# A change to a kernel

A Trainium2 kernel in raw Bass. Each change is traced through the code before it is run; then its result is given, and at the end why.

## The inputs

From the reference program:

~~~python
kernel_name = 'mk_adj_ffn_d1_adj_256_fb2ed0'
~~~

The reference program's inputs, by name, type and shape:

~~~text
x: float32 [64, 256, 256]
adj: float32 [64, 256, 256]
L0_gnn_epsilon: float32 []
L0_gnn_W1: float32 [256, 1024]
L0_gnn_b1: float32 [1024]
L0_gnn_rms_weight: float32 [1024]
L0_gnn_W2: float32 [1024, 256]
L0_gnn_b2: float32 [256]
L0_ffn_Wt: float32 [1024, 256]
L0_ffn_bt: float32 [1024]
L0_ffn_sl_cvx: float32 [1024, 8]
L0_ffn_of_cvx: float32 [1024, 8]
L0_ffn_sl_ccv: float32 [1024, 8]
L0_ffn_of_ccv: float32 [1024, 8]
L0_ffn_alpha: float32 [1024]
L0_ffn_Wc: float32 [256, 1024]
L0_ffn_bc: float32 [1024]
L0_ffn_Wg: float32 [256, 1024]
L0_ffn_bg: float32 [1024]
L0_ffn_Wd: float32 [1024, 256]
L0_ffn_bd: float32 [256]
~~~

## The kernel

This version passes the check below. Parts that the changes do not touch are left out, as marked.

~~~python
from contextlib import ExitStack
import concourse.bass as bass
from concourse import mybir
P = 128
F32 = mybir.dt.float32
BF16 = mybir.dt.bfloat16
ALU = mybir.AluOpType
ACT = mybir.ActivationFunctionType
ds = bass.ds
LN_EPS = 1e-5
RMS_EPS = 1e-6
UNIT = 32
# ... lines 13 to 18 stand in the diff
    if n > 4:
        with eng.Fori(1, n // 2 - 1) as h:
            body(h * 2, h, 0)
            body(h * 2 + 1, h, 1)
    body(n - 2, n // 2 - 1, 0)
    body(n - 1, n // 2 - 1, 1)
def early(i):
    return isinstance(i, int) and i < 2
class Shared:
    def __init__(self, nc, ctx, io):
        self.nc, self.io = nc, io
        self.B, self.N, self.D = io["x"].shape
        self.F = io["L0_gnn_W1"].shape[1]
        self.T = self.B * self.N
        self.FT, self.DH = self.F // P, self.D // P
        self.NT = self.T // P
        self.NP = io["L0_ffn_sl_cvx"].shape[1]
        def sb(name, shape, dt=F32):
            return ctx.enter_context(nc.sbuf_tensor(name, shape, dt))
        def dram(name, shape, dt=F32):
            return nc.dram_tensor(name, shape, dt, kind="Internal").ap()
        T, D, F, FT, NT, NP = self.T, self.D, self.F, self.FT, self.NT, self.NP
# ... lines 41 to 50 stand in the diff
        self.eps = sb("eps", [P, 1])
        self.coef = sb("coef", [P, 4, FT, NP])
        self.b2, self.bd = sb("b2", [P, D]), sb("bd", [P, D])
        self.mv = sb("mv", [P, NT, 2])
        self.rstd = sb("rstd", [P, NT])
        self.nt = sb("newton", [P, 2, NT])
    def hold_weights(self, ctx):
        self.wt = ctx.enter_context(self.nc.sbuf_tensor("wt", [P, self.FT, self.D + 1], F32))
        self.cut = ctx.enter_context(self.nc.sbuf_tensor("cut", [P, self.FT, self.D // 2], F32))
def newton_rsqrt(dve, sh, n, var, root, done, at):
    y, z = sh
    dve.reciprocal(y, root).then_inc(done, 1)
    dve.wait_ge(done, at + 1)
    dve.tensor_tensor(z, y, y, ALU.mult).then_inc(done, 1)
    dve.wait_ge(done, at + 2)
    dve.tensor_tensor(z, z, var, ALU.mult).then_inc(done, 1)
    dve.wait_ge(done, at + 3)
    dve.tensor_scalar(z, z, -0.5, 1.5, ALU.mult, ALU.add).then_inc(done, 1)
    dve.wait_ge(done, at + 4)
    dve.tensor_tensor(n, y, z, ALU.mult).then_inc(done, 1)
    dve.wait_ge(done, at + 5)
    return at + 5
def stage_prepare(s):
    nc, io = s.nc, s.io
    D, F, FT, DH = s.D, s.F, s.FT, s.DH
    with ExitStack() as ctx:
        def sb(name, shape, dt=F32):
            return ctx.enter_context(nc.sbuf_tensor(name, shape, dt))
        def sem(name):
            return ctx.enter_context(nc.semaphore(name))
        NQ = D // 2
        C3 = DH + 1
        dwf = sb("p_dw", [P, FT, D + NQ])
        part = sb("p_part", [P, PARTS, C3, F], BF16)
        rest = sb("p_rest", [P, C3, F])
        sig = sb("p_sig", [P, 2, FT])
        psw = ctx.enter_context(nc.psum_tensor("p_psw", [P, C3, F], F32))
        ld, ldw = sem("p_ld"), sem("p_ldw")
        w_done, turned, part_done, rest_done = sem("p_w"), sem("p_turned"), sem("p_part_s"), sem("p_rest_s")
        sig_done, coef_done, ws_out = sem("p_sig_s"), sem("p_coef_s"), sem("p_ws_out")
        cut_done = sem("p_cut_s")
        NLOAD = 14
        with nc.Block() as block:
            @block.sync
            def _(sp):
                sp.dma_start(s.wt[:, :, 0:D], io["L0_ffn_Wt"].rearrange("(c p) d -> p c d", p=P)).then_inc(ldw, 16)
                sp.dma_start(s.ident[:], io["ident"]).then_inc(ldw, 16)
                with nc.allow_non_contiguous_dma("vectors of f, one value a partition"):
                    sp.dma_start(s.bt[:], io["L0_ffn_bt"].rearrange("(c p) -> p c", p=P)).then_inc(ldw, 16)
                    for dst, name in ((s.b1, "L0_gnn_b1"), (s.rw, "L0_gnn_rms_weight"), (s.bc, "L0_ffn_bc"),
                                      (s.bg, "L0_ffn_bg"), (s.al, "L0_ffn_alpha")):
                        sp.dma_start(dst[:], io[name].rearrange("(c p) -> p c", p=P)).then_inc(ld, 16)
                for n, name in enumerate(("sl_cvx", "of_cvx", "sl_ccv", "of_ccv")):
                    sp.dma_start(s.coef[:, n], io[f"L0_ffn_{name}"].rearrange("(c p) n -> p c n", p=P)).then_inc(ld, 16)
                sp.dma_start(s.b2[:], io["L0_gnn_b2"].partition_broadcast(P)).then_inc(ld, 16)
                sp.dma_start(s.bd[:], io["L0_ffn_bd"].partition_broadcast(P)).then_inc(ld, 16)
                sp.dma_start(s.eps[:], io["L0_gnn_epsilon"].partition_broadcast(P)).then_inc(ld, 16)
                sp.wait_ge(part_done, 3)
                for m in range(PARTS):
                    for g in range(2):
# ... lines 111 to 114 left out
                        sp.dma_start(s.ws_d[m, g, FT // 2 * D:], part[0:UNIT, m, 0, g * P:(g + 1) * P]).then_inc(ws_out, 16)
# ... lines 116 to 122 left out
            def _(pool):
                pool.memset(s.wt[:, :, D:D + 1], 0.0).then_inc(w_done, 1)
# ... lines 125 to 142 left out
            def _(dve):
                dve.wait_ge(ldw, 48)
                dve.wait_ge(w_done, 1)
                for f in range(FT):
                    dve.tensor_scalar(s.wt[:, f, 0:D], s.wt[:, f, 0:D], s.bt[:, f:f + 1], None,
                                      ALU.add).then_inc(w_done, 1)
# ... lines 149 to 155 left out
                dve.tensor_copy(dwf[:, :, D + NQ - 1:D + NQ], s.wt[:, :, D - 3:D - 2]).then_inc(w_done, 1)
                dve.tensor_tensor(s.cut[:, :, 0:NQ - 1], s.wt[:, :, 2:D:2], s.wt[:, :, 1:D - 1:2],
                                  ALU.subtract).then_inc(cut_done, 1)
                dve.tensor_copy(s.cut[:, :, NQ - 1:NQ], s.wt[:, :, D - 1:D]).then_inc(cut_done, 1)
# ... lines 160 to 169 left out
def stage_gnn(s):
    nc, io = s.nc, s.io
    D, F, FT, DH, N = s.D, s.F, s.FT, s.DH, s.N
# ... lines 173 to 175 left out
    W = TT * P
    NI = s.T // W
    with ExitStack() as ctx:
        def sb(name, shape, dt=F32):
            return ctx.enter_context(nc.sbuf_tensor(name, shape, dt))
        def ps(name, shape):
            return ctx.enter_context(nc.psum_tensor(name, shape, F32))
        def sem(name):
            return ctx.enter_context(nc.semaphore(name))
# ... lines 185 to 213 left out
        ld_w = sem("g_ld_w")
        ld_x, ld_a = [sem("g_ldx0"), sem("g_ldx1")], [sem("g_lda0"), sem("g_lda1")]
        ones_done, xn_done, xb_done = sem("g_ones_s"), sem("g_xn_s"), sem("g_xb_s")
        t_ready, diag_in, side_in = sem("g_t_ready"), sem("g_diag_in"), sem("g_side_in")
        a_ready, agg_done = sem("g_a_ready"), sem("g_agg_s")
        h_ready, h_done, sq_done, sqa_done = sem("g_h_ready"), sem("g_h_s"), sem("g_sq_s"), sem("g_sqa_s")
        ss_ready, root_done, rs_done = sem("g_ss"), sem("g_root_s"), sem("g_rs_s")
        v_done, silu_done = sem("g_v_s"), sem("g_silu")
        y_ready, x1_done, stat_done = sem("g_y"), sem("g_x1_s"), sem("g_stat_s")
        stats_taken = sem("g_stats_taken")
        xst_done, xst_taken, xroot_done = sem("g_xst"), sem("g_xst_taken"), sem("g_xroot_s")
        x1_out = [sem("g_out0"), sem("g_out1")]
# ... lines 226 to 229 left out
        XST = 2 * TT + 6
        RS_STEPS = 6
        def is0(i):
            return isinstance(i, int) and i == 0
        with nc.Block() as block:
            @block.sync
            def _(sp):
                def store(i, par):
                    sp.wait_ge(x1_done, i + 1)
                    sp.dma_start(ov[:, ds(i * TT, TT), :], x1[:, par]).then_inc(x1_out[par], 16)
                def load_x(i, par):
                    sp.dma_start(xin[:, par], xv[:, ds(i * TT, TT), :]).then_inc(ld_x[par], 16)
                def load_adj(i, par):
                    sp.dma_start(adj[:, par], av[:, ds(i * TT, TT), :]).then_inc(ld_a[par], 16)
# ... lines 244 to 252 left out
                for par in range(2):
                    load_x(par, par)
                    load_adj(par, par)
                    if par == 0:
                        sp.dma_start(w1[:], io["L0_gnn_W1"].rearrange("(c p) f -> p c f", p=P)).then_inc(ld_w, 16)
                        sp.dma_start(w2[:], io["L0_gnn_W2"].rearrange("(c p) d -> p c d", p=P)).then_inc(ld_w, 16)
# ... lines 259 to 264 left out
            def _(pool):
                pool.memset(ones[:], 1.0).then_inc(ones_done, 1)
                b2 = s.b2[:].unsqueeze(1).to_broadcast([P, TT, D])
                def step(i, hh, par):
                    for f in range(1, FT):
                        pool.wait_ge(sq_done, i * FT + f + 1)
                        if f == 1:
                            if not is0(i):
                                pool.wait_ge(ss_ready, i)
                            pool.tensor_tensor(sqa[:], sq[:, 0], sq[:, 1], ALU.add).then_inc(sqa_done, 2)
                        else:
                            pool.wait_ge(sqa_done, i * FT + f)
                            pool.tensor_tensor(sqa[:], sqa[:], sq[:, f % 2], ALU.add).then_inc(sqa_done, 1)
# ... lines 278 to 280 left out
                    pool.tensor_tensor(xb[:, par], xin[:, par], b2, ALU.add).then_inc(xb_done, 1)
                steps(pool, NI, step)
            @block.tensor
            def _(pe):
# ... lines 285 to 340 left out
                def step(i, hh, par):
                    last = isinstance(i, int) and i == NI - 1
# ... lines 343 to 357 left out
            def _(act):
# ... lines 359 to 379 left out
                def step(i, hh, par):
                    last = isinstance(i, int) and i == NI - 1
# ... lines 382 to 400 left out
            def _(dve):
                def x_stats(i, hh, par, k):
# ... lines 403 to 413 left out
                    else:
                        dve.wait_ge(xst_done, i * XST + 2 * TT)
                        dve.tensor_scalar(xvar[:], xaggr[:, :, 1], LN_EPS, None, ALU.add).then_inc(xst_done, 1)
                def normalise(i, hh, par):
                    at = i * XST + (2 * TT + 1)
                    dve.wait_ge(xst_done, at)
# ... lines 420 to 444 left out
                def finish(i, hh, par, k):
                    if k == 0:
# ... lines 447 to 449 left out
                        dve.tensor_tensor(x1[:, par], ps_y[:], xb[:, par], ALU.add).then_inc(x1_done, 1)
# ... lines 451 to 459 left out
                    else:
                        dve.wait_ge(stat_done, i * (2 * TT + 1) + 2 * TT + 1)
                        dve.tensor_copy(s.mv[:, ds(i * TT, TT), :], aggr[:]).then_inc(stat_done, 1)
                FINISH = TT + 3
                def step(i, hh, par):
                    last = isinstance(i, int) and i == NI - 1
                    for f in range(FT):
# ... lines 467 to 469 left out
                        dve.tensor_scalar(h[:, par, f], ps_h[:, f % 2], s.b1[:, f:f + 1], None, ALU.add)\
# ... lines 471 to 473 left out
                        if not last and 2 <= f:
                            x_stats(i + 1, hh + par, 1 - par, f - 2)
                    if not last:
# ... lines 477 to 479 left out
                    at = i * RS_STEPS
                    dve.tensor_scalar(var[:], ps_ss, 1.0 / F, RMS_EPS, ALU.mult, ALU.add).then_inc(rs_done, 1)
                    dve.wait_ge(root_done, i + 1)
                    dve.wait_ge(rs_done, at + 1)
                    if not is0(i):
                        dve.wait_ge(v_done, i * 2)
                    newton_rsqrt(dve, (tmp[:, 0], tmp[:, 1]), rs[:], var[:], root[:], rs_done, at + 1)
                    dve.wait_ge(sq_done, (i + 1) * FT)
                    half = FT // 2
                    rb = rs[:].unsqueeze(1).to_broadcast([P, half, W])
# ... lines 490 to 492 left out
                assert FT > FINISH and FT == TT + 4
# ... lines 494 to 497 left out
def stage_norm(s):
    nc = s.nc
    D, DH = s.D, s.DH
    TT = 4
    W = TT * P
    NI = s.T // W
    with ExitStack() as ctx:
        def sb(name, shape, dt=F32):
            return ctx.enter_context(nc.sbuf_tensor(name, shape, dt))
        def sem(name):
            return ctx.enter_context(nc.semaphore(name))
# ... lines 509 to 512 left out
        xT = sb("n_xT", [P, 2, DH, W])
        dxT = sb("n_dxT", [P, 2, DH, W])
        part = sb("n_part", [P, 2, PARTS, DH, W], BF16)
        rest = sb("n_rest", [P, 2, DH, W])
        pst = ctx.enter_context(nc.psum_tensor("n_ps", [P, 2, 2, DH, W], F32))
        ld_x = [sem("n_ldx0"), sem("n_ldx1")]
        out = [sem("n_out0"), sem("n_out1")]
        var_done, root_done, pad_done = sem("n_var"), sem("n_root_s"), sem("n_pad")
        xn_done, dx_done, turned = sem("n_xn_s"), sem("n_dx_s"), sem("n_turned")
        hi_done, mid_done, rest_done, lo_done, xT_done = (
            sem("n_hi"), sem("n_mid"), sem("n_rest_s"), sem("n_lo"), sem("n_xT_s"))
        dxT_done = sem("n_dxT_s")
        xv = s.x1_d.rearrange("(n p) d -> p n d", p=P)
        NOUT = 2 + PARTS
        with nc.Block() as block:
            @block.sync
            def _(sp):
                def store(i, par):
                    sp.wait_ge(lo_done, i + 1)
                    sp.wait_ge(xT_done, i + 1)
# ... lines 533 to 539 stand in the diff
                                     part[:, par, m]).then_inc(out[par], 16)
                def load(i, par):
                    sp.dma_start(xin[:, par], xv[:, ds(i * TT, TT), :]).then_inc(ld_x[par], 16)
                def step(i, h, par):
                    sp.wait_ge(xn_done, (i + 1) * TT)
                    load(i + 2, par)
                    store(i, par)
                load(0, 0)
                load(1, 1)
                steps(sp, NI - 2, step)
                store(NI - 2, 0)
                store(NI - 1, 1)
                for par in range(2):
                    sp.wait_ge(out[par], 16 * NOUT * (NI // 2))
            @block.gpsimd
            def _(pool):
                for par in range(2):
                    pool.memset(xn[:, par, :, D:D + 1], 0.0).then_inc(pad_done, 1)
                pool.wait_ge(pad_done, 2)
# ... lines 559 to 566 left out
            def _(pe):
                def step(i, h, par):
                    for k in range(2):
# ... lines 570 to 576 left out
                        src = xn if k == 0 else dx
                        for t in range(TT):
                            for c in range(DH):
                                mm = pe.transpose(pst[:, par, k, c, t * P:(t + 1) * P],
                                                  src[:, par, t, c * P:(c + 1) * P], s.ident[:])
# ... lines 582 to 584 left out
            def _(act):
                act.wait_ge(var_done, 1)
                act.activation(root[:], s.nt[:, 0], ACT.Sqrt).then_inc(root_done, 1)
                def step(i, h, par):
# ... lines 589 to 593 left out
                    act.activation(dxT[:, par], pst[:, par, 1], ACT.Identity).then_inc(dxT_done, 1)
# ... lines 595 to 599 left out
            def _(dve):
                dve.tensor_scalar(s.nt[:, 0], s.mv[:, :, 1], LN_EPS, None, ALU.add).then_inc(var_done, 1)
# ... lines 602 to 604 left out
                def normalise(i, h, par):
# ... lines 606 to 609 left out
                    for t in range(TT):
                        dve.tensor_scalar(xn[:, par, t, 0:D], xin[:, par, t], s.mv[:, ds(i * TT + t, 1), 0],
                                          s.rstd[:, ds(i * TT + t, 1)], ALU.subtract, ALU.mult)\
                            .then_inc(xn_done, 1)
                normalise(0, 0, 0)
                def step(i, h, par):
                    if not (isinstance(i, int) and i == NI - 1):
                        normalise(i + 1, h + par, 1 - par)
                    dve.wait_ge(hi_done, i + 1)
                    if not early(i):
                        dve.wait_ge(lo_done, i - 1)
                    dve.tensor_tensor(rest[:, par], pst[:, par, 1], part[:, par, 0], ALU.subtract).then_inc(rest_done, 1)
                    dve.wait_ge(mid_done, i + 1)
                    dve.wait_ge(rest_done, i + 1)
                    dve.tensor_tensor(part[:, par, 2], rest[:, par], part[:, par, 1], ALU.subtract).then_inc(lo_done, 1)
                steps(dve, NI, step)
def stage_tropical(s):
    nc, io = s.nc, s.io
# ... lines 628 to 638 stand in the diff
    XR = 8
    X_IN = PARTS * 16
    ROUND = 2 * D
    CHAIN = 2 * NQ
    with ExitStack() as ctx:
        def sb(name, shape, dt=F32):
            return ctx.enter_context(nc.sbuf_tensor(name, shape, dt))
        def sem(name):
            return ctx.enter_context(nc.semaphore(name))
        ax = sb("t_ax", [P, NU, AW], BF16)
        vx = sb("t_vx", [P, NU, VW], BF16)
        awt = [sb(f"t_awt{g}", [P, UNIT, P], BF16) for g in range(2)]
        vwt = [sb(f"t_vwt{g}", [P, 2, UQ, P], BF16) for g in range(2)]
# ... lines 652 to 657 stand in the diff
        ax7_in, ax_in, vx7_in, vx_in = sem("t_ax7_in"), sem("t_ax_in"), sem("t_vx7_in"), sem("t_vx_in")
        awt_in, vwt_in = [sem("t_awt_in0"), sem("t_awt_in1")], [sem("t_vwt_in0"), sem("t_vwt_in1")]
# ... lines 660 to 667 stand in the diff
                def load_ax(a, u):
# ... lines 669 to 680 stand in the diff
                                     s.ws_d[:, g, ds(pair * D + u * UNIT + half * HA, HA), :]).then_inc(awt_in[half], 16)
                def load_vwt(pair, u, side):
                    for g in range(2):
                        sp.dma_start(vwt[g][SEL:ROWS, side], s.wp_d[:, g, ds(pair * NQ + u * UQ, UQ), :])\
                            .then_inc(vwt_in[side], 16)
                def rows(b, n, q):
                    with sp.Fori(0, UQ // XR) as i:
# ... lines 688 to 694 stand in the diff
                    b = sp.snap(a * 2 + e)
                    n = sp.snap(a * (8 * CHAIN) + e * (4 * CHAIN) + v * (2 * UNIT) + (k * NU + h * 4) * (2 * UNIT))
                    pair = sp.snap(e * 2 + k)
                    vpair, u = 2 * k + h, v + h * 4
                    rows(b, n, v * UNIT)
                    load_vwt(vpair, v * 2 + 1, 1)
                    load_awt(pair, u, 1)
                    if opening and h == 0:
                        load_ax(a, NU - 1)
                    else:
                        load_ax(a + e if k else a, u - 1)
                    if opening:
                        load_vx(b, NU - 1)
                    else:
                        load_vx(b + 1 if k and h else b, v * 2 - 1)
                    rows(b, n + UNIT, v * UNIT + UQ)
                    load_vwt(vpair, v * 2 + 2, 0)
                    load_awt(pair, u + 1, 0)
                    load_vx(b + 1 if k and h else b, v * 2)
                for g in range(2):
                    sp.dma_start(awt[g][0:SEL], io["sel"]).then_inc(const_in, 16)
                for u in range(NU - 1):
# ... lines 717 to 721 left out
                with sp.Fori(0, NA) as a:
                    with sp.Fori(0, 2) as e:
                        for k in range(2):
                            for h in range(2):
                                unit(a, e, k, h, 0)
                                with sp.Fori(1, 4) as v:
                                    unit(a, e, k, h, v)
                for half in range(2):
                    sp.wait_ge(awt_in[half], (NA * 4 * NU + 1 - half) * 32)
                    sp.wait_ge(vwt_in[half], (NV * 4 * (NU // 2) + 1 - half) * 32)
                sp.wait_ge(ax7_in, NA * 4 * X_IN)
                sp.wait_ge(ax_in, (NA * 4 + 1) * (NU - 1) * X_IN)
                sp.wait_ge(vx7_in, NV * 4 * X_IN)
                sp.wait_ge(vx_in, (NV * 4 + 1) * (NU - 1) * X_IN)
            @block.gpsimd
            def _(pool):
                for n, x in enumerate((vx, ax)):
# ... lines 739 to 768 stand in the diff
                pe.wait_ge(pad_done, 4)
                def a_pass(j, u, g, begin):
                    for lo in range(0, AW, BANK):
                        hi = min(lo + BANK, AW)
                        mm = pe.matmul(achain[g][:, lo:hi], awt[g][:, j, :], ax[:, u, lo:hi],
                                       start=begin, stop=True, skip_group_check=True)
                    mm.then_inc(a_summed, 1)
                def v_pass(side, q, u, g, begin):
                    for lo in range(0, VW, BANK):
                        hi = min(lo + BANK, VW)
                        mm = pe.matmul(vchain[g][:, lo:hi], vwt[g][:, side, q, :], vx[:, u, lo:hi],
                                       start=begin, stop=True, skip_group_check=True)
                    mm.then_inc(v_summed, 1)
                def unit(a, e, k, h, v):
                    begin = isinstance(v, int)
                    n = pe.snap(a * (4 * ROUND) + e * (2 * ROUND) + k * ROUND + (v + h * 4) * (2 * UNIT))
                    w = pe.snap(a * (4 * NU * 32) + e * (2 * NU * 32) + k * (NU * 32) + (v + h * 4) * 32 + 32)
                    vw = pe.snap(a * (8 * NU * 16) + e * (4 * NU * 16) + k * (2 * NU * 16) + (v + h * 4) * 32 + 32)
                    if begin and h == 0:
                        pe.wait_ge(ax_in, (a * 4 + e * 2 + k) * ((NU - 1) * X_IN) + (NU - 1) * X_IN)
                    else:
                        pe.wait_ge(ax7_in, (a * 4 + e * 2 + k) * X_IN + X_IN)
                    if begin:
                        pe.wait_ge(vx_in, (a * 8 + e * 4 + k * 2 + h) * ((NU - 1) * X_IN) + (NU - 1) * X_IN)
                    for j in range(UNIT):
                        q, vu = j % UQ, j // UQ
                        if begin and j == UQ:
                            pe.wait_ge(vx7_in, (a * 8 + e * 4 + k * 2 + h) * X_IN + X_IN)
                        if j % HA == 0:
                            pe.wait_ge(awt_in[j // HA], w)
                        if q == 0:
                            pe.wait_ge(vwt_in[vu], vw)
                        for g in range(2):
                            pe.wait_ge(a_relued, n + (2 * j + g + 1))
                            a_pass(j, v + h * 4, g, begin and h == 0 and j == 0)
                            pe.wait_ge(v_maxed, n + (2 * j + g + 2 * XR - 1))
                            v_pass(vu, q, v * 2 + vu, g, begin and j == 0)
                with pe.Fori(0, NA) as a:
                    with pe.Fori(0, 2) as e:
                        with pe.Fori(0, 2) as k:
                            for h in range(2):
                                unit(a, e, k, h, 0)
                                with pe.Fori(1, 4) as v:
                                    unit(a, e, k, h, v)
# ... lines 813 to 831 stand in the diff
                    dve.memset(awt[g][SEL:P], 0.0).then_inc(wt_pad, 1)
                    dve.memset(vwt[g][SEL:P], 0.0).then_inc(wt_pad, 1)
                dve.wait_ge(const_in, 32)
                for g in range(2):
                    for side in range(2):
                        dve.tensor_tensor(vwt[g][0:SEL, side], awt[g][0:SEL, 0:UNIT:2, :], awt[g][0:SEL, 1:UNIT:2, :],
                                          ALU.add).then_inc(pick_done, 1)
                dve.sem_inc(v_maxed, 2 * XR)
                def rows(c, p, k, last):
                    n = dve.snap(c * CHAIN + k * (2 * XR))
                    seen = dve.snap(c * (NQ // XR * 16) + k * 16 + 16)
                    for r in range(XR):
                        dve.wait_ge(row_in[r], seen)
                        for g in range(2):
                            dve.wait_ge(v_summed, n + (2 * r + g + 1))
                            cut = s.cut[:, ds(p * 2 + g, 1), ds(k * XR + r, 1)].rearrange("p a b -> p (a b)")
                            chain = vchain[g][:, 0:VW]
                            if last and r == XR - 1:
                                dve.wait_ge(v_out[g], c * 16 + 16)
                                ins = dve.scalar_tensor_tensor(vout[g][:], row[:, r], cut, chain, ALU.add, ALU.max)
                            else:
                                ins = dve.scalar_tensor_tensor(chain, row[:, r], cut, chain, ALU.max, ALU.max)
                            ins.then_inc(v_maxed, 1)
                with dve.Fori(0, NV) as b:
                    with dve.Fori(0, 4) as p:
                        c = b * 4 + p
                        with dve.Fori(0, NQ // XR - 1) as k:
                            rows(c, p, k, False)
                        rows(c, p, NQ // XR - 1, True)
def stage_ffn(s):
    nc, io = s.nc, s.io
    D, F, FT, DH, NP = s.D, s.F, s.FT, s.DH, s.NP
    TT = 8
    W = TT * P
    BANK = 512
    NI = s.T // W
    TR = 4
    GR = 4
    OT = 2
    OQ = TT // OT
    CHAIN = 3
# ... lines 873 to 876 left out
    DV = len(ORDER)
# ... lines 878 to 886 left out
    assert (NP, FT % GR, FT % TR, X0 + 3, DOWN * DOWN_SLOTS) == (8, 0, 0, NP, TT * (FT + 1))
    with ExitStack() as ctx:
        def sb(name, shape, dt=F32):
            return ctx.enter_context(nc.sbuf_tensor(name, shape, dt))
        def ps(name, shape):
            return ctx.enter_context(nc.psum_tensor(name, shape, F32))
        def sem(name):
            return ctx.enter_context(nc.semaphore(name))
        wc, wg = sb("f_wc", [P, DH, F]), sb("f_wg", [P, DH, F])
# ... lines 896 to 899 left out
        diag = sb("f_diag", [P, FT, CHAIN, P])
        xT = sb("f_xT", [P, 2, DH, W])
        x1 = sb("f_x1", [P, TT, D])
        t = sb("f_t", [P, TR, W])
        cl = sb("f_cl", [P, 2, FT, W])
        gate = sb("f_gate", [P, GR, W])
        cvx, ccv = sb("f_cvx", [P, 2, W]), sb("f_ccv", [P, W])
        piece = sb("f_piece", [P, AR, W])
        ps_h = ps("f_ps_h", [P, 2, W])
        ps_o = ps("f_ps_o", [P, 2, OT, D])
        chain = ps("f_chain", [P, W])
        ld_w, ld_wd, tables_done, diag_done = sem("f_ld_w"), sem("f_ld_wd"), sem("f_tables"), sem("f_diag_s")
        ld_xT = [sem("f_ldxT0"), sem("f_ldxT1")]
        ld_x1 = sem("f_ldx1")
        ld_t = [sem(f"f_ldt{r}") for r in range(TR)]
        h_ready, h_read, chain_fresh = sem("f_h_ready"), sem("f_h_read"), sem("f_chain_fresh")
        piece_done, relued, chained, alu_done = sem("f_piece_s"), sem("f_relued"), sem("f_chained"), sem("f_alu")
        o_ready, o_done, out = sem("f_o_ready"), sem("f_o_done"), sem("f_out")
        x1v = s.x1_d.rearrange("(n p) d -> p n d", p=P)
        ov = io["out"].rearrange("b n d -> (b n) d").rearrange("(n p) d -> p n d", p=P)
        xTv = s.xT_d.rearrange("(c p) t -> p c t", p=P)
        AHEAD = 4
        def is0(i):
            return isinstance(i, int) and i == 0
        def is_last(i):
            return isinstance(i, int) and i == NI - 1
        def gelu_read(i, f):
            return i * (2 * FT) + (2 * f + 3 if f % 2 == 0 else 2 * f + 2)
        def done(i, f, name):
            return (i * FT + f) * DV + (FIRST if is0(i) and f == 0 else POS)[name]
        def done_before(i, f, name):
            return done(i, f - 1, name) if f > 0 else done(i - 1, FT - 1, name)
        with nc.Block() as block:
            @block.sync
            def _(sp):
                def load_xT(i, h, par):
                    if not early(i):
                        sp.wait_ge(h_ready, (i - 1) * (2 * FT))
                    sp.dma_start(xT[:, par], xTv[:, :, ds(i * W, W)]).then_inc(ld_xT[par], 16)
                def load_x1(i):
                    if not is0(i):
                        sp.wait_ge(out, i * 16)
                    sp.dma_start(x1[:], x1v[:, ds(i * TT, TT), :]).then_inc(ld_x1, 16)
                def store(i):
                    sp.wait_ge(o_done, (i + 1) * OQ)
                    sp.dma_start(ov[:, ds(i * TT, TT), :], x1[:]).then_inc(out, 16)
                load_xT(0, 0, 0)
                sp.dma_start(wg[:], io["L0_ffn_Wg"].rearrange("(c p) f -> p c f", p=P)).then_inc(ld_w, 16)
                sp.dma_start(wc[:], io["L0_ffn_Wc"].rearrange("(c p) f -> p c f", p=P)).then_inc(ld_w, 16)
                def step(i, h, par):
# ... lines 950 to 956 stand in the diff
                            sp.dma_start(wd[:], io["L0_ffn_Wd"].rearrange("(c p) d -> p c d", p=P)).then_inc(ld_wd, 16)
                        if f == 2 and not early(i):
                            store(i - 2)
                        if f == 3 and not is0(i):
                            load_x1(i - 1)
                steps(sp, NI, step)
                store(NI - 2)
                load_x1(NI - 1)
                store(NI - 1)
                sp.wait_ge(out, NI * 16)
            @block.gpsimd
            def _(pool):
                pool.wait_ge(tables_done, 5)
                for f in range(FT):
                    for m in range(CHAIN):
                        slope = dif[:, 0, f, m + 1:m + 2] if m < CHAIN - 1 else s.coef[:, 0, f, CHAIN:CHAIN + 1]
                        pool.tensor_scalar(diag[:, f, m], s.ident[:], slope, None, ALU.mult).then_inc(diag_done, 1)
            @block.tensor
            def _(pe):
                NB = W // BANK
# ... lines 977 to 991 left out
                def link(i, f, m):
                    pe.wait_ge(relued, i * (FT * CHAIN) + (f * CHAIN + m + 1))
                    for b in range(W // BANK):
                        mm = pe.matmul(chain[:, b * BANK:(b + 1) * BANK], diag[:, f, m],
                                       t[:, f % TR, b * BANK:(b + 1) * BANK], start=False, stop=True,
                                       skip_group_check=True)
                    mm.then_inc(chained, 1)
                def down(i, par, part, after):
                    if part == 0:
                        pe.wait_ge(alu_done, after)
                    for j in range(part * DOWN, (part + 1) * DOWN):
# ... lines 1003 to 1006 left out
                        if f < 0:
                            mm = pe.matmul(ps_o[:, q % 2, k % OT], s.ident[:], s.bd[:], start=True, stop=False)
# ... lines 1009 to 1035 left out
                pe.wait_ge(diag_done, FT * CHAIN)
# ... lines 1037 to 1041 left out
            def _(act):
# ... lines 1043 to 1047 left out
                def product_ahead(i, f, par, k):
# ... lines 1049 to 1052 left out
                    if f % 2 == 0:
                        if not (is0(i) and f == 0):
                            act.wait_ge(alu_done, done(i, f, "end_mul") if k == 1 else done_before(i, f, "end_mul"))
# ... lines 1056 to 1060 left out
                def step(i, h, par):
                    for f in range(FT):
                        n = i * FT + f
                        ti = t[:, f % TR]
                        def room(k):
                            if k >= AR:
                                act.wait_ge(alu_done, done(i, f, USED[k - AR]))
# ... lines 1068 to 1078 left out
                        def link(m):
                            act.wait_ge(chained, n * CHAIN + m)
                            act.activation(chain[:], chain[:], ACT.Relu, bias=dif[:, 1, f, m:m + 1])\
                                .then_inc(relued, 1)
                        act.wait_ge(ld_t[f % TR], i * (FT // TR * 16) + (f // TR * 16 + 16))
# ... lines 1084 to 1111 left out
            def _(dve):
# ... lines 1113 to 1121 left out
                dve.tensor_tensor(base[:], coef[:, 1, :, X0], coef[:, 3, :, C0], ALU.add).then_inc(tables_done, 1)
                dve.wait_ge(tables_done, 5)
                def end(i, f, par, k, at):
                    x, g = cvx[:, f % 2], cl[:, par, f]
                    dve.wait_ge(alu_done, at)
# ... lines 1127 to 1132 left out
                    elif k == 2:
                        dve.tensor_tensor(x, x, gate[:, f % GR], ALU.mult).then_inc(alu_done, 1)
                    else:
                        dve.tensor_tensor(g, g, x, ALU.add).then_inc(alu_done, 1)
                def step(i, h, par):
                    for f in range(FT):
# ... lines 1139 to 1147 left out
                        def after(name):
                            dve.wait_ge(alu_done, done(i, f, name))
                        def end_before(k):
                            if not very_first:
                                at = (i * FT + f) * DV + 2 * k
# ... lines 1153 to 1166 left out
                        pair = take(2)
# ... lines 1168 to 1178 left out
                        dve.wait_ge(chained, (i * FT + f + 1) * CHAIN)
# ... lines 1180 to 1191 left out
                def finish(i, q):
# ... lines 1193 to 1196 left out
                    dve.tensor_tensor(x, ps_o[:, q % 2], x, ALU.add).then_inc(o_done, 1)
# ... lines 1198 to 1213 left out
def kernel(**inputs):
# ... lines 1215 to 1226 left out
    io = {name: nc.dram_tensor(f"in_{name}", a.shape, mybir.dt.from_np(a.dtype), kind="ExternalInput").ap()
          for name, a in arrays.items()}
    io["out"] = nc.dram_tensor("out_x", arrays["x"].shape, F32, kind="ExternalOutput").ap()
# ... lines 1230 to 1232 left out
~~~

## The check

Each version is built for the chip and then run in the instruction-level simulator with its race detector on. The run must end, and the outputs must be finite and agree with the reference within bounds. A version can fail by a data race, a semaphore race, a deadlock, NaN or inf, wrong values, a read of memory that it has not written, or a refusal by the build. The simulator fills memory that was never written with NaN and refuses most reads of bytes that still belong to an earlier tile.

## Change 1, to the kernel above

~~~diff
--- before.py
+++ after.py
@@ -13,6 +13,8 @@
 PARTS = 3
 SEL = PARTS * UNIT
 ROWS = SEL + PARTS
+BIG = 3.4028234663852886e38
+A_WIDE, V_WIDE = 992, 720
 def steps(eng, n, body):
     body(0, 0, 0)
     body(1, 0, 1)
@@ -41,10 +43,10 @@
         self.x1_d = dram("x1_scratch", [T, D])
         self.xT_d = dram("xT_scratch", [D, T])
         self.dxs_d = dram("dxs_scratch", [PARTS, D, T], BF16)
-        self.dx_d = dram("dx_scratch", [D // 2, T])
+        self.dx_d = dram("dx_scratch", [D, T])
         self.ws_d = dram("ws_scratch", [PARTS, 2, FT // 2 * D + UNIT, P], BF16)
         self.wp_d = dram("wp_scratch", [PARTS, 2, FT // 2 * (D // 2) + UNIT // 2, P], BF16)
-        self.t_d = dram("t_scratch", [F, T])
+        self.t_d = dram("t_scratch", [F, A_WIDE + T + V_WIDE])
         self.ident = sb("ident", [P, P])
         self.b1, self.rw, self.bc, self.bg, self.bt, self.al = (
             sb(n, [P, FT]) for n in ("b1", "rw", "bc", "bg", "bt", "al"))
@@ -533,7 +535,7 @@
                     sp.dma_start(s.xT_d.rearrange("(c p) t -> p c t", p=P)[:, :, ds(i * W, W)], xT[:, par])\
                         .then_inc(out[par], 16)
                     sp.wait_ge(dxT_done, i + 1)
-                    sp.dma_start(s.dx_d.rearrange("(c p) t -> p c t", p=P // 2)[:, :, ds(i * W, W)], dxT[1::2, par])\
+                    sp.dma_start(s.dx_d.rearrange("(c p) t -> p c t", p=P)[:, :, ds(i * W, W)], dxT[:, par])\
                         .then_inc(out[par], 16)
                     for m in range(PARTS):
                         sp.dma_start(s.dxs_d[m].rearrange("(c p) t -> p c t", p=P)[:, :, ds(i * W, W)],
@@ -628,11 +630,12 @@
     D, F, FT, T = s.D, s.F, s.FT, s.T
     NU = D // UNIT
     BANK = 512
-    AW, VW = 960, 692
-    NA, NV = 7, 14
-    V_END = NV * VW
-    A_STEP = (T - V_END - AW) // (NA - 1)
-    assert A_STEP <= AW and V_END + A_STEP * (NA - 1) + AW == T
+    AW, VW = A_WIDE, V_WIDE
+    NA, NV = 6, 12
+    NG = 2
+    GW = (T - NA * AW - NV * VW) // NG
+    assert NA * AW + NV * VW + NG * GW == T
+    GR = 4
     NQ = D // 2
     UQ = UNIT // 2
     HA = UNIT // 2
@@ -652,6 +655,8 @@
         row = sb("t_row", [P, XR, VW])
         aout = [sb(f"t_aout{g}", [P, AW]) for g in range(2)]
         vout = [sb(f"t_vout{g}", [P, VW]) for g in range(2)]
+        grow = sb("t_grow", [P, 2, GR, GW])
+        grun = sb("t_grun", [P, FT, GW])
         achain = [ctx.enter_context(nc.psum_tensor(f"t_achain{g}", [P, 2 * BANK], F32)) for g in range(2)]
         vchain = [ctx.enter_context(nc.psum_tensor(f"t_vchain{g}", [P, 2 * BANK], F32)) for g in range(2)]
         const_in, pad_done, wt_pad, pick_done = sem("t_const"), sem("t_pad"), sem("t_wt_pad"), sem("t_pick")
@@ -660,8 +665,11 @@
         row_in = [sem(f"t_row_in{r}") for r in range(XR)]
         a_summed, a_relued, v_summed, v_maxed = sem("t_a_summed"), sem("t_a_relued"), sem("t_v_summed"), sem("t_v_maxed")
         a_out, v_out = [sem("t_a_out0"), sem("t_a_out1")], [sem("t_v_out0"), sem("t_v_out1")]
-        def a_begin(a):
-            return a * -A_STEP + (T - AW)
+        grow_in = [sem("t_grow_in0"), sem("t_grow_in1")]
+        g_moved, g_maxed, g_out = sem("t_g_moved"), sem("t_g_maxed"), sem("t_g_out")
+        room_clear = sem("t_room_clear")
+        def v_begin(b):
+            return b * -VW + (T - VW)
         with nc.Block() as block:
             @block.sync
             def _(sp):
@@ -669,12 +677,12 @@
                     arrived = ax7_in if isinstance(u, int) and u == NU - 1 else ax_in
                     for m in range(PARTS):
                         sp.dma_start(ax[m * UNIT:(m + 1) * UNIT, ds(u, 1), :],
-                                     s.dxs_d[m, ds(u * UNIT, UNIT), ds(a_begin(a), AW)]).then_inc(arrived, 16)
+                                     s.dxs_d[m, ds(u * UNIT, UNIT), ds(a * AW, AW)]).then_inc(arrived, 16)
                 def load_vx(b, u):
                     arrived = vx7_in if isinstance(u, int) and u == NU - 1 else vx_in
                     for m in range(PARTS):
                         sp.dma_start(vx[m * UNIT:(m + 1) * UNIT, ds(u, 1), :],
-                                     s.dxs_d[m, ds(u * UNIT, UNIT), ds(b * VW, VW)]).then_inc(arrived, 16)
+                                     s.dxs_d[m, ds(u * UNIT, UNIT), ds(v_begin(b), VW)]).then_inc(arrived, 16)
                 def load_awt(pair, u, half):
                     for g in range(2):
                         sp.dma_start(awt[g][SEL:ROWS, half * HA:(half + 1) * HA, :],
@@ -688,7 +696,7 @@
                         m = sp.snap(n + i * (2 * XR))
                         for r in range(XR):
                             sp.wait_ge(v_maxed, m + (2 * r + 2))
-                            sp.dma_start(row[:, r], s.dx_d[ds(q + i * XR + r, 1), ds(b * VW, VW)]
+                            sp.dma_start(row[:, r], s.dx_d[ds((q + i * XR) * 2 + (2 * r + 1), 1), ds(v_begin(b), VW)]
                                          .rearrange("a t -> (a t)").partition_broadcast(P)).then_inc(row_in[r], 16)
                 def unit(a, e, k, h, v):
                     opening = isinstance(v, int)
@@ -739,30 +747,45 @@
                     pool.memset(x[SEL:P], 0.0).then_inc(pad_done, 1)
                     pool.wait_ge(pad_done, 2 * n + 1)
                     pool.memset(x[SEL:ROWS], 1.0).then_inc(pad_done, 1)
-                def store_v(a, e, k, h):
-                    done = pool.snap(a * (8 * CHAIN) + e * (4 * CHAIN) + (2 * k + h + 1) * CHAIN + (2 * XR - 1))
-                    for g in range(2):
-                        pool.wait_ge(v_maxed, done + g)
-                        f0 = ((2 * k + h) * 2 + g) * P
-                        pool.dma_start(s.t_d[f0:f0 + P, ds(a * (2 * VW) + e * VW, VW)], vout[g][:]).then_inc(v_out[g], 16)
-                def store_a(a, e, k):
-                    done = pool.snap(a * (4 * ROUND) + e * (2 * ROUND) + (k + 1) * ROUND + 1)
-                    for g in range(2):
-                        pool.wait_ge(a_relued, done + g)
-                        pool.dma_start(s.t_d[ds(e * (4 * P) + (2 * k + g) * P, P), ds(a_begin(a), AW)], aout[g][:])\
-                            .then_inc(a_out[g], 16)
-                for g in range(2):
-                    pool.dma_start(vout[g][:, 0:P], io["ident"]).then_inc(v_out[g], 16)
-                    pool.dma_start(aout[g][:, 0:P], io["ident"]).then_inc(a_out[g], 16)
-                with pool.Fori(0, NA) as a:
-                    with pool.Fori(0, 2) as e:
-                        for k in range(2):
-                            for h in range(2):
-                                store_v(a, e, k, h)
-                            store_a(a, e, k)
-                for g in range(2):
-                    pool.wait_ge(v_out[g], 16 + NV * 4 * 16)
-                    pool.wait_ge(a_out[g], 16 + NA * 4 * 16)
+                pool.wait_ge(pad_done, 4)
+                for x in (*aout, *vout):
+                    pool.memset(x[:], 0.0).then_inc(room_clear, 1)
+                def load_rows(n, at):
+                    pool.dma_start(grow[:, n % 2], s.dx_d[n * GR:(n + 1) * GR, ds(at, GW)].partition_broadcast(P))\
+                        .then_inc(grow_in[n % 2], 16)
+                NL = D // GR
+                at = NA * AW
+                with pool.Fori(0, NG) as c:
+                    begin = pool.snap(c * GW + at)
+                    moves = pool.snap(c * (FT * D))
+                    maxes = pool.snap(c * (FT * (D - 1)))
+                    loads = pool.snap(c * (NL // 2 * 16))
+                    load_rows(0, begin)
+                    load_rows(1, begin)
+                    for d in range(D):
+                        n = d // GR
+                        if d % GR == 0:
+                            pool.wait_ge(grow_in[n % 2], loads + (n // 2 * 16 + 16))
+                        for f in range(FT):
+                            k = d * FT + f
+                            if d > 0:
+                                pool.wait_ge(g_maxed, maxes + (k - FT + 1))
+                            if k >= 2:
+                                pool.wait_ge(g_moved, moves + (k - 1))
+                            src = grow[:, n % 2, d % GR]
+                            old = grun[:, f] if d else s.wt[:, f, 0:1].to_broadcast([P, GW])
+                            pool.tensor_tensor(grun[:, f], old, src, ALU.add).then_inc(g_moved, 1)
+                            if 2 <= k < (D - 1) * FT + 2:
+                                e, g = (k - 2) // FT, (k - 2) % FT
+                                pool.tensor_scalar(grun[:, g], grun[:, g], BIG, s.wt[:, g, e + 1:e + 2],
+                                                   ALU.min, ALU.max).then_inc(g_maxed, 1)
+                        if d % GR == GR - 1 and n + 2 < NL:
+                            pool.wait_ge(g_moved, moves + (d * FT + FT))
+                            load_rows(n + 2, begin)
+                    for f in range(FT):
+                        pool.wait_ge(g_moved, moves + ((D - 1) * FT + f + 1))
+                        pool.dma_start(s.t_d[f * P:(f + 1) * P, ds(begin + A_WIDE, GW)], grun[:, f]).then_inc(g_out, 16)
+                    pool.wait_ge(g_out, c * (FT * 16) + FT * 16)
             @block.tensor
             def _(pe):
                 pe.wait_ge(pick_done, 4)
@@ -813,19 +836,52 @@
             @block.scalar
             def _(act):
                 act.sem_inc(a_relued, 2)
-                def unit(n, c, last):
+                def store_v(b, vpair, chains):
+                    for g in range(2):
+                        act.wait_ge(v_maxed, chains + (2 * XR - 1 + g))
+                        f0 = (vpair * 2 + g) * P
+                        act.dma_start(s.t_d[f0:f0 + P, ds(v_begin(b) + A_WIDE, VW)], vout[g][:]).then_inc(v_out[g], 16)
+                def store_a(a, pair, rounds):
+                    for g in range(2):
+                        act.wait_ge(a_relued, rounds + (g + 1))
+                        act.dma_start(s.t_d[ds(pair * (2 * P) + g * P, P), ds(a * AW + (A_WIDE), AW)], aout[g][:])\
+                            .then_inc(a_out[g], 16)
+                def unit(a, e, k, u):
+                    n = act.snap(a * (4 * ROUND) + e * (2 * ROUND) + k * ROUND + u * (2 * UNIT))
+                    last = isinstance(u, int) and u == NU - 1
                     for j in range(UNIT):
                         for g in range(2):
                             act.wait_ge(a_summed, n + (2 * j + g + 1))
                             if last and j == UNIT - 1:
-                                act.wait_ge(a_out[g], c * 16 + 16)
+                                act.wait_ge(a_out[g], (a * 4 + e * 2 + k) * 16 + 16)
                                 act.activation(aout[g][:], achain[g][:, 0:AW], ACT.Identity).then_inc(a_relued, 1)
                             else:
                                 act.activation(achain[g][:, 0:AW], achain[g][:, 0:AW], ACT.Relu).then_inc(a_relued, 1)
-                with act.Fori(0, NA * 4) as c:
-                    with act.Fori(0, NU - 1) as u:
-                        unit(act.snap(c * ROUND + u * (2 * UNIT)), c, False)
-                    unit(act.snap(c * ROUND + (NU - 1) * (2 * UNIT)), c, True)
+                        if isinstance(u, int) and j == 4:
+                            if u == 0 and k == 0:
+                                store_a(a + e - 1, e * -2 + 3, n)
+                                store_v(a * 2 + e - 1, 3, n)
+                            elif u == 0:
+                                store_a(a, e * 2, n)
+                                store_v(a * 2 + e, 1, n)
+                            elif u == 4:
+                                store_v(a * 2 + e, 2 * k, n)
+                act.wait_ge(room_clear, 4)
+                with act.Fori(0, NA) as a:
+                    with act.Fori(0, 2) as e:
+                        for k in range(2):
+                            unit(a, e, k, 0)
+                            with act.Fori(1, 4) as u:
+                                unit(a, e, k, u)
+                            unit(a, e, k, 4)
+                            with act.Fori(5, NU - 1) as u:
+                                unit(a, e, k, u)
+                            unit(a, e, k, NU - 1)
+                store_a(NA - 1, 3, NA * 4 * ROUND)
+                store_v(NV - 1, 3, NA * 4 * ROUND)
+                for g in range(2):
+                    act.wait_ge(a_out[g], 16 + NA * 4 * 16)
+                    act.wait_ge(v_out[g], 16 + NV * 4 * 16)
             @block.vector
             def _(dve):
                 for g in range(2):
@@ -950,7 +1006,7 @@
                     for f in range(FT):
                         if not (is0(i) and f < TR):
                             sp.wait_ge(alu_done, (i * FT + f - TR + 1) * DV)
-                        sp.dma_start(t[:, f % TR], s.t_d[f * P:(f + 1) * P, ds(i * W, W)]).then_inc(ld_t[f % TR], 16)
+                        sp.dma_start(t[:, f % TR], s.t_d[f * P:(f + 1) * P, ds(i * W + A_WIDE, W)]).then_inc(ld_t[f % TR], 16)
                         if f == 0 and not is_last(i):
                             load_xT(i + 1, h + par, 1 - par)
                         if f == 0 and is0(i):
~~~

### Trace

1. The hunks in order.
 - Constants: `BIG`, `A_WIDE, V_WIDE = 992, 720`.
 - Scratch: `dx_d` grows to [D, T]; `t_d` gains 992 columns in front and 720 behind.
 - stage_norm stores all of `dxT[:, par]` instead of its odd partitions.
 - stage_tropical sizes: AW 992, VW 720, NA 6, NV 12, plus two column groups of width GW.
 - New `grow`, `grun`, `grow_in`, `g_moved`, `g_maxed`, `g_out`, `room_clear`; `a_begin` becomes `a * AW`, and `v_begin` counts down.
 - SP loads use the new begins and odd rows of `dx_d`.
 - Pool loses the stores of `aout`/`vout` and gains memsets and its own max recurrence.
 - ACT gains the stores, and its loop is split by u.
 - stage_ffn reads `t_d` at `i * W + A_WIDE`.

2. Sizes. The old assertion with D=256 fits T=16384: 14*692=9688, (16384-9688-960)/6=956, and 9688+5736+960=16384. FT is 8 from `FT == TT + 4` with TT=4. New: 6*992=5952, 12*720=8640, and the remaining 1792 gives GW=896. A covers 0..5952. V covers `b * -VW + (T - VW)`, from 15664 down to 7744. G covers 5952..7744. There is neither gap nor overlap. NU=8, ROUND=512, CHAIN=256.

3. Prefetch past the end. On the last round SP calls `load_ax(a + e, ...)` with 6: columns 5952..6944. `load_vx(b + 1, ...)` with 12 starts at 16384-13*720=7024. Both lie inside T. The final SP waits use NA and NV, and the loops are NA × 2 × 2 × 2 units, so their counts scale along.

4. `dx_d`. The old rows were partition 2p+1 of each c, so old row q is index 2q+1. The new read is `(q + i * XR) * 2 + (2 * r + 1)`; the first trip gives 1, and the last (q=96+16, i=1, r=7) gives 255. The store has shape [128, 2, 512] on both sides, still behind `dxT_done`, and is still one increment of `out`. This closes.

5. Space. Tropical: ax 15872, vx 11520, awt 16384, vwt 16384, row 23040, aout 7936, vout 5760, grow 28672, grun 28672, together 154240 bytes. Shared tensors with wt and cut add about 18.7 KB. About 173 KB is well below 208 KiB. In PSUM, 992 and 720 columns fit the 1024 of each chain, and each piece stays within one bank of 512.

6. ACT stores of A: is the right tile stored? At k=0, u=0 it is `store_a(a + e - 1, e * -2 + 3, n)`: e=0 gives (a-1, pair 3), e=1 gives (a, pair 1). At k=1 it is (a, e*2). These are the rounds just ended. `a_relued` starts at 2, so g=0 of the ended round brings it to n+1 and g=1 to n+2; the wait is `rounds + (g + 1)`. The first trip, a=-1, has column -992+992=0, the padding, and stores the memset zeros after `act.wait_ge(room_clear, 4)`. It is initialised and in bounds.

7. ACT stores of V. At u=4, n contains 256, and `store_v(a * 2 + e, 2 * k, n)` waits for `chains + 15 + g`. DVE starts at 16, so chain 0 ends at 271 (g=0) and 272 (g=1): equal. At k=1, u=0, n is 512 and vpair 1; at k=1, u=4, vpair 2; the next e stores vpair 3 of b-1. b=-1 begins at 16384+992=17376 and ends at 18096, exactly the width of `t_d`. After the loops, `store_v(NV - 1, 3, 12288)` matches 12*1024.

8. Room semaphores. `v_out[g]`: 48 in-loop stores plus one is 49*16=784, and the final wait is 16+768=784. `a_out[g]`: 24+1=25, 400 against 16+384. DVE's last row of chain c waits `c * 16 + 16`, met by the store of chain c-1; ACT's Identity waits for the same shape. Only one DMA per g is in flight, so partial completion counts cannot mix, which is the danger the Trainium skill's DMA page warns of. DVE has no wait on `room_clear`, but `v_out` follows the DMA, which follows ACT's wait on it, so memset and DVE write are ordered.

9. Can ACT block the chain at j=4? To have finished `a_summed` for j=4, g=1, PE has already passed `v_maxed >= n + 8 + 15` at j=4, g=0. The store asks for only n+16. The wait is already met, and DVE is blocked only at the chain's last row, long after. No cycle.

10. Pool adds and maxes. Add k at (d, f) waits `maxes + (k - FT + 1)`. The max of (d-1, f) is number k-8, count k-7, issued at step k-6, earlier in the queue. The max at step k treats add k-2, with `g_moved >= moves + (k - 1)`. First: k=2 does e=0, g=0 and waits 1. Middle: k=10 waits `g_maxed` 3, the max of (0, 2), issued at k=4. Last: k=2041 gives e=254, g=7, so there are 2040 maxes = FT*(D-1). Add 2047 waits 2040. The bases c*2048 and c*2040 agree.

11. `grow`. Each parity receives 32 loads per c, 512 counts, and `loads` is c*512. Row group n waits n//2*16+16. `load_rows(n + 2)` follows `g_moved` at d*8+8, so all readers of that slot are complete. For c=1, the end waits on all final adds and on `g_out` (8 DMAs, 128 per c) before `grow` and `grun` are reused. The broadcast source is [P, 4, 896], equal to the slot. How `partition_broadcast` treats a two-dimensional AP is not printed; its one-dimensional use passes, so this remains a small build doubt.

12. Values. Is dx of the sign the recurrence needs? V uses `max(row, cut)` with cut = w[d+1]-w[d], and ends with row + cut where cut = w[255]. That fits dx[d] = x[d]-x[d+1] and dx[255]=x[255]. G starts with w0+dx0 = w0+x0-x1, takes the max with w1, adds dx1, and ends in the max of x+w. `BIG` is finite fp32 max, so the min changes nothing. `s.wt` holds bt already (prepare's `ALU.add`) and is allocated with `cut`, which this stage also reads. Pool's compute operands are in SBUF only, so Pool's lack of PSUM access is respected.

13. Columns in `t_d`. G writes `begin + A_WIDE`, A and V add A_WIDE, and ffn reads `i * W + A_WIDE`; the padding is never read. `g_out`, `a_out` and `v_out` are all waited for to their full counts before the block ends.

14. Neighbours on Pool: memsets of distinct tensors need no wait among themselves. Removed Pool stores took their `v_out`/`a_out` waits along, and ACT has them now. Pool DMAs neither cast nor transpose; ACT's are plain fp32, legal for HWDGE.

15. Weighing: no fault found. The riskiest access is the in-place max on `grun` overlapped with adds, closed by `pool.wait_ge(g_moved, moves + (k - 1))` and the `g_maxed` wait. What remains is builder doubt over the broadcast load and the many register-based waits. The forecast is a pass.

Verdict before the run: it passes the check (chance of passing: 84 in 100).

### Result

The version passed the check. It also gave the right result on a Trainium2 chip.

## Why change 1 passed

A near version failed with a data race:

~~~text
RaceCondition: Serialization hazard (Pool instruction with Q7 core 0 writing SBUF partitions 96-111 then Pool instruction with Q7 core 6 writing SBUF partitions 96-111): the earlier instruction is Pool instruction #301 and engine Pool is only synchronized with Pool instructions through #300 when the current instruction issues; two Q7 cores both reading, or both writing, the same 16 SBUF partitions at the same time can corrupt data and hang the Pool engine (seen on trn2 hardware). Make the Pool engine wait for the earlier instruction's completion before it issues the current one.
Earlier instruction:
[cut]
~~~

From that version to this one:

~~~diff
--- before.py
+++ after.py
@@ -748,4 +748,5 @@
                     pool.wait_ge(pad_done, 2 * n + 1)
                     pool.memset(x[SEL:ROWS], 1.0).then_inc(pad_done, 1)
+                pool.wait_ge(pad_done, 4)
                 for x in (*aout, *vout):
                     pool.memset(x[:], 0.0).then_inc(room_clear, 1)
@@ -767,14 +768,16 @@
                             pool.wait_ge(grow_in[n % 2], loads + (n // 2 * 16 + 16))
                         for f in range(FT):
-                            run, src = grun[:, f], grow[:, n % 2, d % GR]
-                            if d == 0:
-                                pool.tensor_scalar(run, src, s.wt[:, f, 0:1], None, ALU.add).then_inc(g_moved, 1)
-                            else:
-                                pool.wait_ge(g_maxed, maxes + ((d - 1) * FT + f + 1))
-                                pool.tensor_tensor(run, run, src, ALU.add).then_inc(g_moved, 1)
-                            if d < D - 1:
-                                pool.wait_ge(g_moved, moves + (d * FT + f + 1))
-                                pool.tensor_scalar(run, run, BIG, s.wt[:, f, d + 1:d + 2], ALU.min, ALU.max)\
-                                    .then_inc(g_maxed, 1)
+                            k = d * FT + f
+                            if d > 0:
+                                pool.wait_ge(g_maxed, maxes + (k - FT + 1))
+                            if k >= 2:
+                                pool.wait_ge(g_moved, moves + (k - 1))
+                            src = grow[:, n % 2, d % GR]
+                            old = grun[:, f] if d else s.wt[:, f, 0:1].to_broadcast([P, GW])
+                            pool.tensor_tensor(grun[:, f], old, src, ALU.add).then_inc(g_moved, 1)
+                            if 2 <= k < (D - 1) * FT + 2:
+                                e, g = (k - 2) // FT, (k - 2) % FT
+                                pool.tensor_scalar(grun[:, g], grun[:, g], BIG, s.wt[:, g, e + 1:e + 2],
+                                                   ALU.min, ALU.max).then_inc(g_maxed, 1)
                         if d % GR == GR - 1 and n + 2 < NL:
                             pool.wait_ge(g_moved, moves + (d * FT + FT))
~~~

The easiest break is on Pool, between two memsets of different tensors. `SEL` is 96, so `pool.memset(x[SEL:ROWS], 1.0)` starts at partition 96. Its Q7 cores are counted from there, so core 0 writes partitions 96-111. The next memsets, `pool.memset(x[:], 0.0)` over `aout` and `vout`, start at 0, so there core 6 has 96-111. The message gives the rule: two Q7 cores must not both read, or both write, the same 16 partitions at once, whichever tensor holds the bytes. The GPSIMD page adds that consecutive Pool instructions are no barrier between cores.

In the loop, `pool.wait_ge(pad_done, 2 * n + 1)` reaches only 3 for `ax`, which leaves the fourth memset unwaited. The near version went straight on to the full-height memsets. Its message reports exactly core 0 writing 96-111, then core 6 writing 96-111, with Pool synchronized only through #300 and #301 open. #301 is likely the last `x[SEL:ROWS]` memset, since the message does not name the tensors. `pool.wait_ge(pad_done, 4)` covers that fourth memset before the core map shifts. Afterwards the printed Pool compute operands all start at partition 0, so the map stays fixed. The data dependences of the recurrence are held by the `g_moved` and `g_maxed` waits.

The trace in hindsight. The forecast was right, but the deciding wait was missed. Step 14 is false: "memsets of distinct tensors need no wait among themselves". The `ax` memset starting at 96 and the first `aout` memset starting at 0 do need one, and `pool.wait_ge(pad_done, 4)` supplies it. Step 15 therefore names the recurrence on `grun` as riskiest and passes over this pair. Step 3 is false in "NA × 2 × 2 × 2 units": with four values of v, SP runs 6 × 2 × 2 × 2 × 4 = 192 units.

Steps 7, 8, 10 and 11 recount correctly. Step 12 rested on the left-out lines that form dx. The pass settles step 11's doubt about the two-dimensional `partition_broadcast` and step 15's about the register-based waits, and the chip run also gave the right result.

To carry over. When Pool compute instructions are added after ones whose operands start at another partition, map the Q7 cores from each start partition and check for a completion wait where the map shifts, even if the tensors differ.
